# A change to a kernel

A Trainium2 kernel in Tile for eight cores. Each change is traced through the code before it is run; then its result is given, and at the end why.

## The inputs

From the reference program:

~~~python
kernel_name = 'mk_decoder_preln_d1_seqx_r4_e6a87b'
~~~

The reference program's inputs, by name, type and shape, before any split over the cores:

~~~text
x: bfloat16 [4, 512, 512]
ctx_2048: bfloat16 [4, 512, 512]
L0_attn_Wk: bfloat16 [512, 512]
L0_attn_Wv: bfloat16 [512, 512]
L0_attn_Wr: bfloat16 [512, 512]
L0_attn_Wo: bfloat16 [512, 512]
L0_attn_tm_k: bfloat16 [1, 1, 512]
L0_attn_tm_v: bfloat16 [1, 1, 512]
L0_attn_tm_r: bfloat16 [1, 1, 512]
L0_attn_time_decay: bfloat16 [512]
L0_attn_time_first: bfloat16 [512]
L0_attn_ln_g: bfloat16 [512]
L0_attn_ln_b: bfloat16 [512]
L0_xattn_w: bfloat16 [512]
L0_xattn_u: bfloat16 [512]
L0_ffn_gate_w: bfloat16 [1408, 512]
L0_ffn_up_w: bfloat16 [1408, 512]
L0_ffn_down_w: bfloat16 [512, 1408]
L0_ffn_gate_s: bfloat16 [1408]
L0_ffn_up_s: bfloat16 [1408]
L0_ffn_down_s: bfloat16 [512]
~~~

## The kernel

This version passes the check below. Parts that the changes do not touch are left out, as marked.

~~~python
import numpy as np
from concourse import mybir
import concourse.bass as bass
from concourse import masks
A = mybir.AluOpType
F = mybir.ActivationFunctionType
F32 = mybir.dt.float32
BF = mybir.dt.bfloat16
GROUPS = [list(range(8))]
P, C, T, NJ, H = 128, 4, 256, 11, 128
IS, IH, HS = 176, 88, 64
EPS = 1e-5
BIG = 1.0e38
SHIFT = 20.0
def input_shard_spec():
    tok = (("core_a", "core_b"), "hbm", None)
    every = ("core_a", "core_b", "hbm")
    return {"x": tok, "ctx_2048": tok, "L0_ffn_gate_w": (every, None), "L0_ffn_up_w": (every, None),
            "L0_ffn_down_w": (every, None), "L0_ffn_gate_s": (every,), "L0_ffn_up_s": (every,),
            "L0_ffn_down_s": (every,)}
def kernel(tc, ins, outs):
    nc = tc.nc
    ve, sc, gp, pe, sp = nc.vector, nc.scalar, nc.gpsimd, nc.tensor, nc.sync
# ... lines 24 to 30 left out
    iota = nc.inline_tensor(np.tile(np.concatenate([np.arange(T), np.arange(H - 1, -1, -1)]).astype(np.float32), (P, 1)), name="step_table")
    with tc.sbuf_pool(name="sb", bufs=1) as sb, \
            tc.psum_pool(name="bk", bufs=5) as bkp, tc.psum_pool(name="tp", bufs=2) as tpp, tc.psum_pool(name="jk", bufs=1) as jkp, \
            tc.manual_schedule():
        shared = {"y2": "kb", "rd2": "rd", "e1": "d1", "e1v": "d2", "x2": "s1", "z3": "kbu",
                  "k2": "PL", "xc3": "xc1", "sq3": "sq1", "hdn": "nWk", "sg": "nWv", "ev": "xx", "dgc": "nWr", "rowmax": "mn", "junk2": "rl", "G": "xmWr", "wv2": "nWk", "lnd": "nWo",
                  "or10": "tWk", "or11": "tWv"}
        def bank(shape=(P, C, H), dt=F32):
            return bkp.tile(list(shape), dt, name="bk", tag="bk")
        def tp(shape, dt):
            return tpp.tile(list(shape), dt, name="tp", tag="tp")
        def st(shape, dt, name, tag=None):
            return sb.tile(list(shape), dt, name=name, tag=tag or shared.get(name, name))
        hsl = [slice(0, H), slice(H, T)]
        jkw = st([P, 512], BF, "jkw")
        jk = jkp.tile([P, 512], F32, name="jk")
        gp.memset(jkw[:], 0.0)
        def keep_warm(n):
            for _ in range(n):
                pe.matmul(jk[:], jkw[:, 0:P], jkw[:], start=True, stop=True)
        def exchange(dst, src):
            with tc.collective(replica_groups=GROUPS, shared_outs=[dst[:]], sems=1) as cc:
                n = cc.remote_dma_broadcast_einops(dst[:], src, remote_sem=cc.sems[0], repeat="R p f -> S p R f")
                cc.wait_inc(cc.sems[0], n, acquire=[dst[:]])
        xt = st([P, 2, 512], BF, "xt")
        xv = ins["x"][0].rearrange("(a p) d -> a p d", p=P)
        wn = {n: st([P, C, 512], BF, "n" + n) for n in ("Wk", "Wv", "Wr", "Wo")}
        def wload(n):
            sp.dma_start(out=wn[n][:], in_=ins["L0_attn_" + n].rearrange("(m p) d -> p m d", p=P))
# ... lines 60 to 65 left out
        def pload(eng, i):
            eng.dma_start(out=pr2[4 * i:4 * i + 4, :], in_=ins[names[i]].rearrange("(c p) -> c p", p=P))
# ... lines 68 to 70 left out
        ct = st([P, 2, 512], BF, "ct")
        gsn = st([IH, 2, 512], BF, "gsn")
        usn = st([IH, 2, 512], BF, "usn")
        dsn = st([HS, NJ * P], BF, "dsn")
        sp.dma_start(out=xt[:, 0, :], in_=xv[0])
        sc.dma_start(out=xt[:, 1, :], in_=xv[1])
# ... lines 77 to 84 left out
        sc.dma_start(out=par[:], in_=table[bass.ds(pid_a, 1), :, :].rearrange("a p f -> (a p) f"))
        sp.dma_start(out=steps[:], in_=iota[:, :])
        slot = (ve.partition_id() // 2) * 2
        ident = st([P, P], BF, "ident")
        ones = st([P, P], BF, "ones")
        eps = st([P, 1], F32, "eps")
        nhalf = st([P, 1], F32, "nhalf")
# ... lines 92 to 99 left out
        warm = st([P, 1], F32, "warm")
        sc.activation(warm[:], zero[:], F.Exp)
        bst = st([P, 2, 6], F32, "bst")
        mv = st([P, 2, 2], F32, "mv")
        v0 = st([P, 2], F32, "v0")
        rs0 = st([P, 2], F32, "rs0")
        xn = st([P, 2, 512], BF, "xn")
        tm = st([P, 12], F32, "tm")
        tmi = st([P, 2 * C], F32, "tmi")
        keep_warm(8)
        tp1 = bank([P, 12], BF)
        pe.transpose(tp1[:], pr1[:], ident[0:12, 0:12])
        sc.copy(tm[:], tp1[:])
        for a in range(2):
            ve.bn_stats(bst[:, a, :], xt[:, a, :])
            ve.bn_aggr(mv[:, a, :], bst[:, a, :])
            ve.tensor_scalar(v0[:, a:a + 1], mv[:, a, 1:2], EPS, None, A.add)
            gp.tensor_tensor(rs0[:, a:a + 1], v0[:, a:a + 1], nhalf[:], A.pow)
        nmu = st([P, 2], F32, "nmu")
        for a in range(2):
            ve.tensor_scalar(xn[:, a, :], xt[:, a, :], mv[:, a, 0:1], rs0[:, a:a + 1], A.subtract, A.mult)
            if a == 0:
                ve.tensor_scalar(tmi[:], tm[:, 0:2 * C], -1.0, 1.0, A.mult, A.add)
                ve.tensor_scalar(nmu[:], mv[:, :, 0], -1.0, None, A.mult)
        ptx = [bank([P, C, H], BF), bank([P, C, H], BF)]
        def xtrans(a):
            for c in range(C):
                pe.transpose(ptx[a][:, c, :], xn[:, a, c * P:(c + 1) * P], ident[:])
        wt = {n: st([P, C, 512], BF, "t" + n) for n in ("Wk", "Wv", "Wr", "Wo")}
        def wtrans(n, h):
            pt = tp([P, 2, 512], BF)
            for q in range(2):
                c = 2 * h + q
                for m in range(C):
                    pe.transpose(pt[:, q, m * P:(m + 1) * P], wn[n][:, m, c * P:(c + 1) * P], ident[:])
            return pt
        def wevac(n, h, pt, copy):
            copy(wt[n][:, 2 * h:2 * h + 2, :], pt[:])
        xx = st([P, C, T], BF, "xx")
        xs = st([P, C, T], BF, "xs")
        hs = st([P, C], BF, "hs")
        hr = st([P, 8, C], BF, "hr")
        diff = st([P, C, T], BF, "diff")
        xtrans(0)
        ve.tensor_copy(xx[:, :, hsl[0]], ptx[0][:])
        ve.tensor_copy(xs[:, :, 1:H + 1], ptx[0][:])
        xtrans(1)
        ve.tensor_copy(hs[:], ptx[1][:, :, H - 1])
        ve.tensor_copy(xx[:, :, hsl[1]], ptx[1][:])
        ve.tensor_copy(xs[:, :, H + 1:T], ptx[1][:, :, 0:H - 1])
        exchange(hr, hs[:])
        gp.memset(wn["Wr"][0:1, 0, 0:2], 0.0)
        gp.memset(wn["Wo"][0:1, 0, 0:2], 0.0)
        gp.memset(gsn[0:1, 0, 0:2], 0.0)
        gp.memset(ct[0:1, 0, 0:2], 0.0)
        wload("Wr")
        wload("Wo")
        sp.dma_start(out=gsn[:], in_=ins["L0_ffn_gate_w"].rearrange("(a p) d -> p a d", p=IH))
        sp.dma_start(out=usn[:], in_=ins["L0_ffn_up_w"].rearrange("(a p) d -> p a d", p=IH))
        sp.dma_start(out=dsn[:], in_=ins["L0_ffn_down_w"][:, :])
        sp.dma_start(out=ct[:], in_=ins["ctx_2048"][0].rearrange("(a p) d -> p a d", p=P))
        wk2 = st([P, C, 512], BF, "wk2")
        wv2 = st([P, C, 512], BF, "wv2")
        pq = st([P, 20], F32, "pq")
        fs = st([P, 5], F32, "fs")
        tp2 = bank([P, 25], BF)
        pe.transpose(tp2[:, 0:20], pr2[:], ident[0:20, 0:20])
        pe.transpose(tp2[0:IH, 20:24], pr3[:], ident[0:4, 0:4])
        pe.transpose(tp2[0:HS, 24:25], pr4[:], ident[0:1, 0:1])
        def ctrans(n, c, new):
            pt = new([P, 512], BF)
            for m in range(C):
                pe.transpose(pt[:, m * P:(m + 1) * P], wn[n][:, m, c * P:(c + 1) * P], ident[:])
            return pt
        def ve_scale(dst, c, pt, sk, o):
            ve.tensor_scalar(dst[:, c, :], pt[:], sk[:, o + c:o + c + 1], None, A.mult)
        def sc_scale(dst, c, pt, sk, o):
            sc.mul(dst[:, c, :], pt[:], sk[:, o + c:o + c + 1])
        kps = [bank([P, 2, T]), bank([P, 2, T])]
        def kmm(ps, w, rhs, c, first, last, ms=range(C)):
            for m in ms:
                pe.matmul(ps[m // 2][:, m % 2, :], w[:, c, m * P:(m + 1) * P], rhs[:, c, :], start=first and m % 2 == 0, stop=last and m % 2 == 1)
# ... lines 182 to 189 left out
        sc_scale(wk, 3, pk[3], tm, 0)
        ve_scale(wk2, 0, pk[0], tmi, 0)
        sc_scale(wk2, 2, pk[2], tmi, 0)
        ve_scale(wk2, 1, pk[1], tmi, 0)
        ve_scale(wk2, 3, pk[3], tmi, 0)
        ve.tensor_scalar(xs[:, :, 0], hr[:, bass.ds(slot, 1), :].rearrange("p a f -> p (a f)"), par[:, 0:1], None, A.mult)
        for c in order:
            kmm(kps, wk, xx, c, c == 0, False)
        pw = {0: ctrans("Wv", 0, tp), 1: ctrans("Wv", 1, tp)}
        sc.copy(pq[:], tp2[:, 0:20])
        sc.copy(fs[0:IH, 0:4], tp2[0:IH, 20:24])
        sc.copy(fs[0:HS, 4:5], tp2[0:HS, 24:25])
        wv = wt["Wv"]
        ve_scale(wv, 0, pw[0], tm, 4)
        ve_scale(wv2, 0, pw[0], tmi, 4)
        sc_scale(wv, 1, pw[1], tm, 4)
        def prms(n, k=C):
            return pq[:, col[n]:col[n] + k]
        kb = st([P, C, T], BF, "kb")
        for m2 in range(2):
            for i, c in enumerate((0, 1, 3, 2)):
                kmm(kps, wk2, xs, c, False, i == 3, (2 * m2, 2 * m2 + 1))
        xm = {"Wr": st([P, C, T], BF, "xmWr")}
        gp.tensor_tensor(diff[:], xx[:], xs[:], A.subtract)
        hgb = st([P, 2 * C], F32, "hgb")
        uu = st([P, 2, C], F32, "uu")
        ew = st([P, C], F32, "ew")
        eu = st([P, C], F32, "eu")
        G = st([P, C, T], BF, "G")
        Gr = st([P, C, H], BF, "Gr")
        g128 = st([P, C], F32, "g128")
        def wcol(c):
            return pq[:, col["xattn_w"] + c:col["xattn_w"] + c + 1]
        vps = [bank([P, 2, T]), bank([P, 2, T])]
        kmm(vps, wv, xx, 0, True, False)
        sc.copy(kb[:, 0:2, :], kps[0][:])
        sc_scale(wv2, 1, pw[1], tmi, 4)
        sc.copy(kb[:, 2:4, :], kps[1][:])
        kmm(vps, wv2, xs, 0, False, False)
        kmm(vps, wv, xx, 1, False, False)
        kmm(vps, wv2, xs, 1, False, False)
        pw[2] = ctrans("Wv", 2, tp)
        pw[3] = ctrans("Wv", 3, tp)
        ve_scale(wv, 2, pw[2], tm, 4)
        ve_scale(wv2, 2, pw[2], tmi, 4)
        sc_scale(wv, 3, pw[3], tm, 4)
        sc_scale(wv2, 3, pw[3], tmi, 4)
        for c in (2, 3):
            kmm(vps, wv, xx, c, False, False)
            kmm(vps, wv2, xs, c, False, c == 3)
        wr = [wtrans("Wr", 0), wtrans("Wr", 1)]
        dgf = st([IH, 4, IH], BF, "dgf")
        gp.tensor_tensor(dgf[:], ident[0:IH, 0:IH].unsqueeze(1).to_broadcast([IH, 4, IH]),
                         fs[0:IH, 0:4].unsqueeze(2).to_broadcast([IH, 4, IH]), A.mult)
        for c in range(C):
            gp.tensor_scalar(xm["Wr"][:, c, :], diff[:, c, :], tm[:, 8 + c:9 + c], 0.0, A.mult, A.add)
        def proj(n):
            ps = [bank([P, 2, T]), bank([P, 2, T])]
            for m in range(C):
                for c in range(C):
                    pe.matmul(ps[m // 2][:, m % 2, :], wt[n][:, c, m * P:(m + 1) * P], xm[n][:, c, :], start=c == 0, stop=c == C - 1)
            return ps
        PL = st([P, C, T], BF, "PL")
        for c in range(C):
            ve.tensor_tensor_scan(PL[:, c, :], zero[:, 0:1].to_broadcast([P, T]), kb[:, c, :], -BIG, A.add, A.max)
        mE = st([P, C], F32, "mE")
        mR = st([P, 8, C], F32, "mR")
        nmE = st([P, C], F32, "nmE")
        ve.tensor_copy(mE[:], PL[:, :, T - 1])
        ve.tensor_scalar(nmE[:], PL[:, :, T - 1], -1.0, None, A.mult)
        exchange(mR, mE[:])
        gp.tensor_tensor(xm["Wr"][:], xm["Wr"][:], xs[:], A.add)
        kbu = st([P, C, T], BF, "kbu")
        gp.tensor_tensor(kbu[:], kb[:], prms("attn_time_first").unsqueeze(2).to_broadcast([P, C, T]), A.add)
        vb = st([P, C, T], BF, "vb")
        ve.tensor_scalar(uu[:, 0, :], prms("xattn_u"), -60.0, 85.0, A.max, A.min)
        ve.tensor_scalar(hgb[:], pq[:, col["attn_ln_g"]:col["attn_ln_g"] + 2 * C], 0.5, None, A.mult)
        ve.tensor_scalar(uu[:, 1, :], uu[:, 0, :], 0.0, 0.5, A.max, A.mult)
        wevac("Wr", 0, wr[0], ve.tensor_copy)
        ve.tensor_scalar(uu[:, 1, :], uu[:, 1, :], -SHIFT, None, A.add)
        wsum = st([P, C], F32, "wsum")
        wmean = st([P, C], F32, "wmean")
        woc = st([P, C, 512], BF, "woc")
        def wo_unit(h):
            pt = wtrans("Wo", h)
            for q in range(2):
                c = 2 * h + q
                sc.activation(wt["Wo"][:, c, :], pt[:, q, :], F.Copy, accum_out=wsum[:, c:c + 1])
        f2l = st([P, C, T], BF, "f2l")
        cE = st([P, 2, C], F32, "cE")
        cR = st([P, 8, 2 * C], F32, "cR")
        junk = st([P, C, T], BF, "junk", "xmWk")
        for c in range(C):
            sc.activation(f2l[:, c, :], kb[:, c, :], F.Exp, bias=nmE[:, c:c + 1], accum_out=cE[:, 1, c:c + 1])
        for m2 in range(2):
            sc.copy(vb[:, 2 * m2:2 * m2 + 2, :], vps[m2][:])
        wevac("Wr", 1, wr[1], sc.copy)
        dgd = st([HS, HS], BF, "dgd")
        gp.tensor_tensor(dgd[:], ident[0:HS, 0:HS], fs[0:HS, 4:5].to_broadcast([HS, HS]), A.mult)
        gl, ul, dl = st([P, C, IS], BF, "gl"), st([P, C, IS], BF, "ul"), st([P, NJ, HS], BF, "dl")
        def share(src, dst, o):
            for h in range(2):
                pt = tp([P, 2, IS], F32)
                for q in range(2):
                    c = 2 * h + q
                    for a in range(2):
                        pe.matmul(pt[:, q, a * IH:(a + 1) * IH], src[:, a, c * P:(c + 1) * P], dgf[:, o + a, :], start=True, stop=True)
                sc.copy(dst[:, 2 * h:2 * h + 2, :], pt[:])
        def share_down():
            for j0, j1 in ((0, 8), (8, NJ)):
                pt = tp([P, j1 - j0, HS], F32)
                for j in range(j0, j1):
                    pe.matmul(pt[:, j - j0, :], dsn[:, j * P:(j + 1) * P], dgd[:], start=True, stop=True)
                sc.copy(dl[:, j0:j1, :], pt[:])
        def share_g():
            share(gsn, gl, 0)
            share(usn, ul, 2)
        rps = proj("Wr")
        mc = st([P, C], F32, "mc")
        ve.tensor_scalar(mc[:], mR[:, bass.ds(slot, 1), :].rearrange("p a f -> p (a f)"), par[:, 0:1], par[:, 2:3], A.mult, A.add)
        PP = st([P, C, T], BF, "PP")
        PS1 = st([P, C, T], BF, "PS1")
        for c in range(C):
            ve.tensor_scalar(PP[:, c, :], PL[:, c, :], mc[:, c:c + 1], None, A.max)
        ve.tensor_copy(PS1[:, :, 0], mc[:])
        d2 = st([P, C, T], BF, "d2")
        ve.tensor_tensor(d2[:], kb[:], PP[:], A.subtract)
        ve.tensor_copy(PS1[:, :, 1:T], PP[:, :, 0:T - 1])
        f2 = st([P, C, T], BF, "f2")
        sc.activation(f2[:], d2[:], F.Exp)
        d1 = st([P, C, T], BF, "d1")
        ve.tensor_tensor(d1[:], PS1[:], PP[:], A.subtract)
        f1 = st([P, C, T], BF, "f1")
        sc.activation(f1[:], d1[:], F.Exp)
        share_g()
        s1 = st([P, C, T], BF, "s1")
        for c in range(C):
            ve.tensor_tensor_reduce(out=junk[:, c, :], in0=f2l[:, c, :], in1=vb[:, c, :], scale=1.0, scalar=0.0,
                                    op0=A.mult, op1=A.add, accum_out=cE[:, 0, c:c + 1])
        exchange(cR, cE[:].rearrange("p a c -> p (a c)"))
        ve.tensor_tensor(s1[:], kbu[:], PS1[:], A.subtract)
        f2v = st([P, C, T], BF, "f2v")
        rl = st([P, C, T], BF, "rl")
        mn = st([P, C, T], BF, "mn")
        ve.tensor_tensor(f2v[:], f2[:], vb[:], A.mult)
        ve.tensor_scalar(mn[:], s1[:], 0.0, None, A.min)
        ve.tensor_scalar(rl[:], s1[:], 0.0, None, A.max)
        th = st([P, C, T], BF, "th")
        eb = st([P, C, T], BF, "eb")
        ea = st([P, C, T], BF, "ea")
        sc.activation(eb[:], mn[:], F.Exp)
        sc.activation(ea[:], rl[:], F.Exp, scale=-1.0)
        for m2 in range(2):
            sc.activation(th[:, 2 * m2:2 * m2 + 2, :], rps[m2][:], F.Tanh, scale=0.5)
        sc.preload_act_table_set("natural_log_exp_and_others")
        ev = st([P, C, T], BF, "ev")
        gT, uT, dT = st([P, C, 8, IS], BF, "gT"), st([P, C, 8, IS], BF, "uT"), st([P, 8, NJ, HS], BF, "dT")
        xcen = st([P, 2, 512], BF, "xcen")
        def gather(dst, src):
            with tc.collective(replica_groups=GROUPS, shared_outs=[dst[:]], sems=1) as cc:
                inc = sum(cc.remote_dma_broadcast_einops(dst[:, c, :, :], src[:, c, :], remote_sem=cc.sems[0], repeat="R p i -> S p R i")
                          for c in range(C))
                cc.wait_inc(cc.sems[0], inc, acquire=[dst[:]])
        gather(gT, gl)
        sc.activation(eu[:], uu[:, 0, :], F.Exp)
        deu = st([P, C, P], BF, "deu")
        gp.tensor_tensor(deu[:], ident[:].unsqueeze(1).to_broadcast([P, C, P]), eu[:].unsqueeze(2).to_broadcast([P, C, P]), A.mult)
        for a in range(2):
            gp.tensor_scalar(xcen[:, a, :], xt[:, a, :], 1.0, nmu[:, a:a + 1], A.mult, A.add)
        for h in range(2):
            gp.tensor_tensor(ev[:, :, hsl[h]], eb[:, :, hsl[h]], vb[:, :, hsl[h]], A.mult)
        ab0 = st([P, 2 * C], F32, "ab0")
        cs = cR[:, bass.ds(slot, 1), :].rearrange("p a f -> p (a f)")
        AA = st([P, C, T + 2], BF, "AA")
        BB = st([P, C, T + 2], BF, "BB")
        ve.tensor_scalar(ab0[:], cs, par[:, 0:1], None, A.mult)
        ve.tensor_scalar(ab0[:, C:], ab0[:, C:], par[:, 1:2], None, A.add)
        ve.tensor_copy(AA[:, :, 0], ab0[:, 0:C])
        ve.tensor_copy(BB[:, :, 0], ab0[:, C:])
        def scan1(S, val, o, h):
            for c in range(C):
                init = ab0[:, o + c:o + c + 1] if h == 0 else S[:, c, H:H + 1]
                ve.tensor_tensor_scan(S[:, c, 1 + h * H:1 + h * H + H], f1[:, c, hsl[h]], val[:, c, hsl[h]], init, A.mult, A.add)
        gr = st([P, C, T], BF, "gr")
        br = st([P, C, T], BF, "br")
        gp.tensor_scalar(br[:, 0, :], th[:, 0, :], hgb[:, C:C + 1], hgb[:, C:C + 1], A.mult, A.add)
        for c in range(1, C):
            gp.tensor_scalar(br[:, c, :], th[:, c, :], hgb[:, C + c:C + c + 1], hgb[:, C + c:C + c + 1], A.mult, A.add)
        gather(uT, ul)
        for c in range(C):
            gp.tensor_scalar(gr[:, c, :], th[:, c, :], hgb[:, c:c + 1], hgb[:, c:c + 1], A.mult, A.add)
        def center_wo():
            gp.tensor_scalar(wmean[:], wsum[:], -1.0 / 512.0, 0.0, A.mult, A.add)
            for c in range(C):
                gp.tensor_scalar(woc[:, c, :], wt["Wo"][:, c, :], 1.0, wmean[:, c:c + 1], A.mult, A.add)
        y = st([P, C, T], BF, "y")
        den = st([P, C, T], BF, "den")
        num = st([P, C, T], BF, "num")
        lnd = st([P, C, T], F32, "lnd")
        rd = st([P, C, T], BF, "rd")
        pden, pnum = [None] * 2, [None] * 2
        def den1(h):
            ve.tensor_tensor(den[:, :, hsl[h]], ea[:, :, hsl[h]], BB[:, :, hsl[h]], A.mult)
            pden[h] = bank()
            for c in range(C):
                pe.matmul(pden[h][:, c, :], ident[:], eb[:, c, hsl[h]], start=True, stop=False)
                pe.matmul(pden[h][:, c, :], ident[:], den[:, c, hsl[h]], start=False, stop=True)
            sc.activation(lnd[:, :, hsl[h]], pden[h][:], F.Ln)
            sc.activation(rd[:, :, hsl[h]], lnd[:, :, hsl[h]], F.Exp, scale=-1.0)
        def num1(h):
            ve.tensor_tensor(num[:, :, hsl[h]], ea[:, :, hsl[h]], AA[:, :, hsl[h]], A.mult)
            pnum[h] = bank()
            for c in range(C):
                pe.matmul(pnum[h][:, c, :], ident[:], ev[:, c, hsl[h]], start=True, stop=False)
                pe.matmul(pnum[h][:, c, :], ident[:], num[:, c, hsl[h]], start=False, stop=True)
        def y1(h):
            ve.tensor_tensor(y[:, :, hsl[h]], pnum[h][:], rd[:, :, hsl[h]], A.mult)
        class Norm:
            def __init__(self, src, name):
                self.src = src
                self.xc = st([P, C, T], BF, "xc" + name)
                self.sq = st([P, C, T], BF, "sq" + name)
                self.lv = st([P, T], F32, "lv" + name)
                self.rs = st([P, 1, T], BF, "rs" + name)
                self.ps = [None, None]
            def mean(self, h):
                self.ps[h] = bank([P, 2, H])
                for c in range(C):
                    pe.matmul(self.ps[h][:, 0, :], ones[:], self.src[:, c, hsl[h]], start=c == 0, stop=c == C - 1)
            def center(self, h):
                s = hsl[h]
                ve.tensor_tensor(self.xc[:, :, s], self.src[:, :, s], self.ps[h][:, 0:1, :].to_broadcast([P, C, H]), A.subtract)
            def var(self, h):
                s = hsl[h]
                ve.tensor_tensor(self.sq[:, :, s], self.xc[:, :, s], self.xc[:, :, s], A.mult)
                if self.ps[h] is None:
                    self.ps[h] = bank([P, 2, H])
                for c in range(C):
                    pe.matmul(self.ps[h][:, 1, :], ones[:], self.sq[:, c, s], start=c == 0, stop=c == C - 1)
                sc.activation(self.lv[:, s], self.ps[h][:, 1, :], F.Ln, bias=eps[:])
                sc.activation(self.rs[:, 0, s], self.lv[:, s], F.Exp, scale=-0.5)
            def var_pool(self, h):
                s = hsl[h]
                ve.tensor_tensor(self.sq[:, :, s], self.xc[:, :, s], self.xc[:, :, s], A.mult)
                for c in range(C):
                    pe.matmul(self.ps[h][:, 1, :], ones[:], self.sq[:, c, s], start=c == 0, stop=c == C - 1)
                ve.tensor_scalar(self.lv[:, s], self.ps[h][:, 1, :], EPS, None, A.add)
                gp.tensor_tensor(self.rs[:, 0, s], self.lv[:, s], nhalf[:].to_broadcast([P, H]), A.pow)
            def rsb(self, h):
                return self.rs[:, :, hsl[h]].to_broadcast([P, C, H])
        n1 = Norm(y, "1")
        n2 = Norm(None, "2")
        rw = st([P, C, T], BF, "rw")
        x1 = st([P, C, T], BF, "x1")
        x1p, x1c = [None, None], [None, None]
        def x1start(h, lst, w, xr, ps):
            lst[h] = ps
            for m in range(C):
                pe.matmul(lst[h][:, m, :], xr[:, h, m * P:(m + 1) * P], ident[:], start=m == 0, stop=False)
                for c in range(C):
                    pe.matmul(lst[h][:, m, :], w[:, c, m * P:(m + 1) * P], br[:, c, hsl[h]], start=False, stop=False)
        def x1end(h, lst, w):
            for m in range(C):
                for c in range(C):
                    pe.matmul(lst[h][:, m, :], w[:, c, m * P:(m + 1) * P], rw[:, c, hsl[h]], start=False, stop=m == C - 1 and c == C - 1)
        def gain(h):
            ve.tensor_tensor(rw[:, :, hsl[h]], n1.xc[:, :, hsl[h]], gr[:, :, hsl[h]], A.mult)
        def rw1(h):
            s = hsl[h]
            ve.tensor_tensor(rw[:, :, s], rw[:, :, s], n1.rsb(h), A.mult)
            x1end(h, x1c, woc)
            sc.copy(n2.xc[:, :, s], x1c[h][:])
        k2 = st([P, C, T], BF, "k2")
        def kk(h):
            ve.tensor_tensor(k2[:, :, hsl[h]], n2.xc[:, :, hsl[h]], n2.rsb(h), A.mult)
        v2 = st([P, C, T], BF, "v2")
        def exchange_dt():
            with tc.collective(replica_groups=GROUPS, shared_outs=[dT[:]], sems=1) as cc:
                n = cc.remote_dma_broadcast_einops(dT[:].rearrange("p r j i -> p r (j i)"), dl[:].rearrange("p j i -> p (j i)"),
                                                   remote_sem=cc.sems[0], repeat="R p i -> S p R i")
                cc.wait_inc(cc.sems[0], n, acquire=[dT[:]])
        scan1(BB, f2, C, 0)
        den1(0)
        wo_unit(0)
        wo_unit(1)
        share_down()
        center_wo()
        exchange_dt()
        scan1(AA, f2v, 0, 0)
        num1(0)
        scan1(BB, f2, C, 1)
        y1(0)
        n1.mean(0)
        den1(1)
        scan1(AA, f2v, 0, 1)
        n1.center(0)
        num1(1)
        n1.var(0)
        gain(0)
        x1start(0, x1c, woc, xcen, bank())
        y1(1)
        n1.mean(1)
        ptc = tp([P, C, T], BF)
        for a in range(2):
            for c in range(C):
                pe.transpose(ptc[:, c, a * P:(a + 1) * P], ct[:, a, c * P:(c + 1) * P], ident[:])
        sc.copy(v2[:], ptc[:])
        sc.activation(ew[:], prms("xattn_w"), F.Exp)
        rw1(0)
        n1.center(1)
        n1.var(1)
        x1start(1, x1c, woc, xcen, bank())
        gain(1)
        n2.var(0)
        rw1(1)
        kk(0)
        m2E = st([P, 2, C], F32, "m2E")
        m2x = st([P, C], F32, "m2x")
        m2R = st([P, 8, C], F32, "m2R")
        b1 = st([P, 2, C], F32, "b1")
        e1 = st([P, C, T], BF, "e1")
        e1v = st([P, C, T], BF, "e1v")
        PQ = [[st([P, C, H + 2], BF, "PQ%d%d" % (i, h)) for h in range(2)] for i in range(2)]
        for i in range(2):
            gp.memset(PQ[i][0][:, :, 0:1], 0.0)
        rowmax = st([P, C, H], BF, "rowmax")
        def kmax(h, dst):
            ve.tensor_tensor(rowmax[:, :, 0:64], k2[:, :, h * H:h * H + 64], k2[:, :, h * H + 64:h * H + H], A.max)
            ve.tensor_tensor(rowmax[:, :, 64:96], rowmax[:, :, 0:32], rowmax[:, :, 32:64], A.max)
            ve.tensor_reduce(dst, rowmax[:, :, 64:96], mybir.AxisListType.X, A.max)
        def bias2(h):
            ve.scalar_tensor_tensor(b1[:, h, :], m2E[:, h, :], -1.0, uu[:, 1, :], A.mult, A.subtract)
        def e2(h):
            for c in range(C):
                sc.activation(e1[:, c, hsl[h]], k2[:, c, hsl[h]], F.Exp, bias=b1[:, h, c:c + 1])
        def ev2(h):
            ve.tensor_tensor(e1v[:, :, hsl[h]], e1[:, :, hsl[h]], v2[:, :, hsl[h]], A.mult)
        def scan2(i, h):
            E = (e1v, e1)[i]
            for c in range(C):
                init = 0.0 if h == 0 else PQi[:, i, c:c + 1]
                ve.tensor_tensor_scan(PQ[i][h][:, c, 1:H + 1], ew[:, c:c + 1].to_broadcast([P, H]), E[:, c, hsl[h]], init, A.mult, A.add)
# ... lines 532 to 537 left out
        def pe2(i, h):
            n2p[i][h] = bank()
            for c in range(C):
                pe.matmul(n2p[i][h][:, c, :], deu[:, c, :], (e1v, e1)[i][:, c, hsl[h]], start=c == 0, stop=False)
                pe.matmul(n2p[i][h][:, c, :], ident[:], PQ[i][h][:, c, 0:H], start=False, stop=False)
        kmax(0, m2E[:, 0, :])
        bias2(0)
        e2(0)
        n2.var(1)
        sc.activation(g128[:], prms("xattn_w"), F.Exp, scale=float(H))
        for h in range(2):
            x1start(h, x1p, wt["Wo"], xt, tp([P, C, H], F32))
            x1end(h, x1p, wt["Wo"])
        scan2(1, 0)
        ev2(0)
        kk(1)
# ... lines 554 to 558 left out
        dmab = st([P, C], F32, "dmab")
        ve.tensor_tensor(dmab[:], m2E[:, 0, :], m2E[:, 1, :], A.subtract)
        sc.activation(fab[:], dmab[:], F.Exp)
        for c in range(C):
            sc.activation(Gr[:, c, :], rsteps, F.Exp, scale=wcol(c))
        for h in range(2):
            sc.copy(x1[:, :, hsl[h]], x1p[h][:])
        scan2(0, 0)
        pe2(1, 0)
        pe2(0, 0)
        for i in range(2):
            ve.tensor_tensor(PQi[:, i, :], PQ[i][0][:, :, H], fab[:], A.mult)
        ev2(1)
        junk2 = st([P, C, H], BF, "junk2")
        for i in range(2):
            for c in range(C):
# ... lines 575 to 591 left out
        def carry(h):
            for i in range(2):
                ve.scalar_tensor_tensor(pqc[:, h, i, :], pq2R[:, bass.ds(slot, 1), i * C:(i + 1) * C].rearrange("p a f -> p (a f)"),
                                        par[:, 0:1], fac[:, h, :], A.mult, A.mult)
        dgc = st([P, 2, 2, C, P], BF, "dgc")
        x2 = st([P, C, T], BF, "x2")
        y2 = st([P, C, T], BF, "y2")
        lnd2 = st([P, C, T], F32, "lnd2", "lnd")
        rd2 = st([P, C, T], BF, "rd2")
        def fix_den(h):
            for c in range(C):
                sc.mul(dgc[:, h, 1, c, :], ident[:], pqc[:, h, 1, c:c + 1])
                pe.matmul(n2p[1][h][:, c, :], dgc[:, h, 1, c, :], G[:, c, hsl[h]], start=False, stop=c == C - 1)
            sc.activation(lnd2[:, :, hsl[h]], n2p[1][h][:], F.Ln)
            sc.activation(rd2[:, :, hsl[h]], lnd2[:, :, hsl[h]], F.Exp, scale=-1.0)
        def fix_num(h):
            for c in range(C):
                ve.tensor_scalar(dgc[:, h, 0, c, :], ident[:], pqc[:, h, 0, c:c + 1], None, A.mult)
                pe.matmul(n2p[0][h][:, c, :], dgc[:, h, 0, c, :], G[:, c, hsl[h]], start=False, stop=c == C - 1)
        n3 = Norm(x2, "3")
        z3 = st([P, C, T], BF, "z3")
        def yy(h):
            s = hsl[h]
            ve.tensor_tensor(y2[:, :, s], n2p[0][h][:], rd2[:, :, s], A.mult)
        def xx2(h):
            s = hsl[h]
            ve.tensor_tensor(x2[:, :, s], y2[:, :, s], x1[:, :, s], A.add)
            n3.mean(h)
        def zz(h):
            ve.tensor_tensor(z3[:, :, hsl[h]], n3.xc[:, :, hsl[h]], n3.rsb(h), A.mult)
        keep_warm(6)
        carry(0)
        fix_den(0)
        fix_num(0)
# ... lines 626 to 639 left out
        hdn = st([P, NJ, T], BF, "hdn")
        sg = st([P, NJ, T], BF, "sg")
        groups = ((0, 4), (4, 8), (8, NJ))
        def gateup(a, g):
            s = hsl[a]
            j0, j1 = groups[g]
            k = j1 - j0
            bks = []
            held[a, g] = bks
            for w in (gT, uT):
                bkt = bank()
                for j in range(j0, j1):
                    for c in range(C):
                        pe.matmul(bkt[:, j - j0, :], w[:, c, :, :].rearrange("p r i -> p (r i)")[:, j * P:(j + 1) * P], z3[:, c, s], start=c == 0, stop=c == C - 1)
                bks.append(bkt)
        def act(a, g):
            s = hsl[a]
            j0, j1 = groups[g]
            k = j1 - j0
            bks = held[a, g]
            sc.activation(sg[:, j0:j1, s], bks[0][:, 0:k, :], F.Silu)
            ve.tensor_tensor(hdn[:, j0:j1, s], bks[1][:, 0:k, :], sg[:, j0:j1, s], A.mult)
        held = {}
        def down(a, cut):
            s = hsl[a]
            w = 512 // cut
            outc = [st([P, 8, w], BF, "or%d%d" % (a, b)) for b in range(cut)]
            with tc.collective(replica_groups=GROUPS, shared_outs=[o[:] for o in outc], sems=cut) as cc:
                inc = []
                for b in range(cut):
                    op = tp([P, w], F32)
                    for c in range(b * C // cut, (b + 1) * C // cut):
                        pe.matmul(op[:, c * P - b * w:(c + 1) * P - b * w], x2[:, c, s], ident[:], start=c == b * C // cut, stop=False)
                    for j in range(NJ):
                        pe.matmul(op[:], hdn[:, j, s], dT[:, b * 8 // cut:(b + 1) * 8 // cut, j, :], start=False, stop=j == NJ - 1)
                    ob = st([P, w], BF, "ob%d%d" % (a, b))
                    ve.tensor_copy(ob[:], op[:])
                    inc.append(cc.remote_dma_broadcast_einops(outc[b][:], ob[:], remote_sem=cc.sems[b], repeat="R p f -> S p R f"))
                for b in range(cut):
                    cc.wait_inc(cc.sems[b], inc[b], acquire=[outc[b][:]])
            dst = outs[0][:, :, :].flatten().rearrange("(r a p b d) -> a b p r d", r=8, a=2, p=P, b=cut)
            for b in range(cut):
                sp.dma_start(out=dst[a, b], in_=outc[b][:])
        gateup(0, 0)
        yy(1)
        xx2(1)
        act(0, 0)
        n3.center(1)
        gateup(0, 1)
        n3.var_pool(1)
        act(0, 1)
        gateup(0, 2)
        zz(1)
        act(0, 2)
        down(0, 1)
        for g in range(3):
            gateup(1, g)
            act(1, g)
        down(1, 2)
~~~

## The check

Each version is built for the chip and then run in the instruction-level simulator with its race detector on. The run must end, and the outputs must be finite and agree with the reference within bounds. A version can fail by a data race, a semaphore race, a deadlock, NaN or inf, wrong values, a read of memory that it has not written, or a refusal by the build. The simulator fills memory that was never written with NaN and refuses most reads of bytes that still belong to an earlier tile. Tile gives a tile its slot at its first write; tiles of one tag take their slots in the order in which the code first writes them, while other ready work may be reordered; a deadlock over slots is found when the kernel is built. The race detector takes semaphore waits and drains, with what follows from them, as order. Queue order serves between TensorE's matmuls and transposes, except in the row-tile case below; on another engine it does not order a compute instruction's write after an earlier compute instruction's read, whatever the distance. It also counts as data races, when nothing orders them, two engines on one PSUM bank and 32-partition quadrant, reads included; two matmuls from different row tiles of one tiling mode into one bank and quadrant; and two Pool instructions in which different Q7 cores both read or both write the same 16 partitions, the cores being counted from each operand's start partition. A wait on an engine's compute instruction covers its earlier compute instructions. Most reads of SBUF or PSUM bytes last written under another tensor's name are refused, padding included.

## Change 1, to the kernel above

~~~diff
--- before.py
+++ after.py
@@ -33,7 +33,7 @@
             tc.psum_pool(name="bk", bufs=5) as bkp, tc.psum_pool(name="tp", bufs=2) as tpp, tc.psum_pool(name="jk", bufs=1) as jkp, \
             tc.manual_schedule():
         shared = {"y2": "kb", "rd2": "rd", "e1": "d1", "e1v": "d2", "x2": "s1", "z3": "kbu",
-                  "k2": "PL", "xc3": "xc1", "sq3": "sq1", "hdn": "nWk", "sg": "nWv", "ev": "xx", "dgc": "nWr", "rowmax": "mn", "junk2": "rl", "G": "xmWr", "wv2": "nWk", "lnd": "nWo",
+                  "k2": "PL", "xc3": "xc1", "sq3": "sq1", "hdn": "nWk", "sg": "nWv", "ev": "xx", "dgc": "nWr", "rowmax": "mn", "junk2": "rl", "G": "xmWr", "lnd": "nWv2",
                   "or10": "tWk", "or11": "tWv"}
         def bank(shape=(P, C, H), dt=F32):
             return bkp.tile(list(shape), dt, name="bk", tag="bk")
@@ -105,7 +105,7 @@
         rs0 = st([P, 2], F32, "rs0")
         xn = st([P, 2, 512], BF, "xn")
         tm = st([P, 12], F32, "tm")
-        tmi = st([P, 2 * C], F32, "tmi")
+        tmi = st([P, 3 * C], F32, "tmi")
         keep_warm(8)
         tp1 = bank([P, 12], BF)
         pe.transpose(tp1[:], pr1[:], ident[0:12, 0:12])
@@ -119,8 +119,12 @@
         for a in range(2):
             ve.tensor_scalar(xn[:, a, :], xt[:, a, :], mv[:, a, 0:1], rs0[:, a:a + 1], A.subtract, A.mult)
             if a == 0:
-                ve.tensor_scalar(tmi[:], tm[:, 0:2 * C], -1.0, 1.0, A.mult, A.add)
+                ve.tensor_scalar(tmi[:], tm[:], -1.0, 1.0, A.mult, A.add)
                 ve.tensor_scalar(nmu[:], mv[:, :, 0], -1.0, None, A.mult)
+        xcen = st([P, 2, 512], BF, "xcen")
+        def xcenter(a):
+            gp.tensor_scalar(xcen[:, a, :], xt[:, a, :], 1.0, nmu[:, a:a + 1], A.mult, A.add)
+        xcenter(0)
         ptx = [bank([P, C, H], BF), bank([P, C, H], BF)]
         def xtrans(a):
             for c in range(C):
@@ -139,7 +143,11 @@
         xs = st([P, C, T], BF, "xs")
         hs = st([P, C], BF, "hs")
         hr = st([P, 8, C], BF, "hr")
-        diff = st([P, C, T], BF, "diff")
+        xm = {n: [st([P, C, T], BF, "m%d%s" % (i, n)) for i in range(2)] for n in ("Wv", "Wr")}
+        def mix(n, i, o):
+            src, scale = ((xx, tm), (xs, tmi))[i]
+            for c in range(C):
+                gp.tensor_scalar(xm[n][i][:, c, :], src[:, c, :], scale[:, o + c:o + c + 1], 0.0, A.mult, A.add)
         xtrans(0)
         ve.tensor_copy(xx[:, :, hsl[0]], ptx[0][:])
         ve.tensor_copy(xs[:, :, 1:H + 1], ptx[0][:])
@@ -157,9 +165,10 @@
         sp.dma_start(out=gsn[:], in_=ins["L0_ffn_gate_w"].rearrange("(a p) d -> p a d", p=IH))
         sp.dma_start(out=usn[:], in_=ins["L0_ffn_up_w"].rearrange("(a p) d -> p a d", p=IH))
         sp.dma_start(out=dsn[:], in_=ins["L0_ffn_down_w"][:, :])
+        xcenter(1)
+        mix("Wv", 0, 4)
         sp.dma_start(out=ct[:], in_=ins["ctx_2048"][0].rearrange("(a p) d -> p a d", p=P))
         wk2 = st([P, C, 512], BF, "wk2")
-        wv2 = st([P, C, 512], BF, "wv2")
         pq = st([P, 20], F32, "pq")
         fs = st([P, 5], F32, "fs")
         tp2 = bank([P, 25], BF)
@@ -195,22 +204,20 @@
         ve.tensor_scalar(xs[:, :, 0], hr[:, bass.ds(slot, 1), :].rearrange("p a f -> p (a f)"), par[:, 0:1], None, A.mult)
         for c in order:
             kmm(kps, wk, xx, c, c == 0, False)
-        pw = {0: ctrans("Wv", 0, tp), 1: ctrans("Wv", 1, tp)}
+        mix("Wv", 1, 4)
+        mix("Wr", 0, 8)
+        wv = [wtrans("Wv", 0), wtrans("Wv", 1)]
         sc.copy(pq[:], tp2[:, 0:20])
         sc.copy(fs[0:IH, 0:4], tp2[0:IH, 20:24])
         sc.copy(fs[0:HS, 4:5], tp2[0:HS, 24:25])
-        wv = wt["Wv"]
-        ve_scale(wv, 0, pw[0], tm, 4)
-        ve_scale(wv2, 0, pw[0], tmi, 4)
-        sc_scale(wv, 1, pw[1], tm, 4)
+        wevac("Wv", 0, wv[0], ve.tensor_copy)
+        wevac("Wv", 1, wv[1], sc.copy)
         def prms(n, k=C):
             return pq[:, col[n]:col[n] + k]
         kb = st([P, C, T], BF, "kb")
         for m2 in range(2):
             for i, c in enumerate((0, 1, 3, 2)):
                 kmm(kps, wk2, xs, c, False, i == 3, (2 * m2, 2 * m2 + 1))
-        xm = {"Wr": st([P, C, T], BF, "xmWr")}
-        gp.tensor_tensor(diff[:], xx[:], xs[:], A.subtract)
         hgb = st([P, 2 * C], F32, "hgb")
         uu = st([P, 2, C], F32, "uu")
         ew = st([P, C], F32, "ew")
@@ -220,35 +227,22 @@
         g128 = st([P, C], F32, "g128")
         def wcol(c):
             return pq[:, col["xattn_w"] + c:col["xattn_w"] + c + 1]
-        vps = [bank([P, 2, T]), bank([P, 2, T])]
-        kmm(vps, wv, xx, 0, True, False)
+        sc.activation(ew[:], prms("xattn_w"), F.Exp)
         sc.copy(kb[:, 0:2, :], kps[0][:])
-        sc_scale(wv2, 1, pw[1], tmi, 4)
         sc.copy(kb[:, 2:4, :], kps[1][:])
-        kmm(vps, wv2, xs, 0, False, False)
-        kmm(vps, wv, xx, 1, False, False)
-        kmm(vps, wv2, xs, 1, False, False)
-        pw[2] = ctrans("Wv", 2, tp)
-        pw[3] = ctrans("Wv", 3, tp)
-        ve_scale(wv, 2, pw[2], tm, 4)
-        ve_scale(wv2, 2, pw[2], tmi, 4)
-        sc_scale(wv, 3, pw[3], tm, 4)
-        sc_scale(wv2, 3, pw[3], tmi, 4)
-        for c in (2, 3):
-            kmm(vps, wv, xx, c, False, False)
-            kmm(vps, wv2, xs, c, False, c == 3)
         wr = [wtrans("Wr", 0), wtrans("Wr", 1)]
+        wevac("Wr", 0, wr[0], sc.copy)
+        wevac("Wr", 1, wr[1], sc.copy)
         dgf = st([IH, 4, IH], BF, "dgf")
         gp.tensor_tensor(dgf[:], ident[0:IH, 0:IH].unsqueeze(1).to_broadcast([IH, 4, IH]),
                          fs[0:IH, 0:4].unsqueeze(2).to_broadcast([IH, 4, IH]), A.mult)
-        for c in range(C):
-            gp.tensor_scalar(xm["Wr"][:, c, :], diff[:, c, :], tm[:, 8 + c:9 + c], 0.0, A.mult, A.add)
         def proj(n):
             ps = [bank([P, 2, T]), bank([P, 2, T])]
-            for m in range(C):
+            for i in range(2):
                 for c in range(C):
-                    pe.matmul(ps[m // 2][:, m % 2, :], wt[n][:, c, m * P:(m + 1) * P], xm[n][:, c, :], start=c == 0, stop=c == C - 1)
+                    kmm(ps, wt[n], xm[n][i], c, i == 0 and c == 0, i == 1 and c == C - 1)
             return ps
+        vps = proj("Wv")
         PL = st([P, C, T], BF, "PL")
         for c in range(C):
             ve.tensor_tensor_scan(PL[:, c, :], zero[:, 0:1].to_broadcast([P, T]), kb[:, c, :], -BIG, A.add, A.max)
@@ -258,34 +252,39 @@
         ve.tensor_copy(mE[:], PL[:, :, T - 1])
         ve.tensor_scalar(nmE[:], PL[:, :, T - 1], -1.0, None, A.mult)
         exchange(mR, mE[:])
-        gp.tensor_tensor(xm["Wr"][:], xm["Wr"][:], xs[:], A.add)
+        mix("Wr", 1, 8)
+        rps = proj("Wr")
         kbu = st([P, C, T], BF, "kbu")
         gp.tensor_tensor(kbu[:], kb[:], prms("attn_time_first").unsqueeze(2).to_broadcast([P, C, T]), A.add)
         vb = st([P, C, T], BF, "vb")
         ve.tensor_scalar(uu[:, 0, :], prms("xattn_u"), -60.0, 85.0, A.max, A.min)
         ve.tensor_scalar(hgb[:], pq[:, col["attn_ln_g"]:col["attn_ln_g"] + 2 * C], 0.5, None, A.mult)
         ve.tensor_scalar(uu[:, 1, :], uu[:, 0, :], 0.0, 0.5, A.max, A.mult)
-        wevac("Wr", 0, wr[0], ve.tensor_copy)
         ve.tensor_scalar(uu[:, 1, :], uu[:, 1, :], -SHIFT, None, A.add)
-        wsum = st([P, C], F32, "wsum")
         wmean = st([P, C], F32, "wmean")
+        wmeanb = st([P, C], BF, "wmeanb")
         woc = st([P, C, 512], BF, "woc")
+        def wo_mean():
+            pm = bank([P, C])
+            for c in range(C):
+                for m in range(C):
+                    pe.matmul(pm[:, c:c + 1], wn["Wo"][:, m, c * P:(c + 1) * P], ones[:, 0:1], start=c == 0 and m == 0, stop=c == C - 1 and m == C - 1)
+            sc.mul(wmean[:], pm[:], -1.0)
+            sc.copy(wmeanb[:], pm[:])
         def wo_unit(h):
             pt = wtrans("Wo", h)
             for q in range(2):
                 c = 2 * h + q
-                sc.activation(wt["Wo"][:, c, :], pt[:, q, :], F.Copy, accum_out=wsum[:, c:c + 1])
+                sc.activation(woc[:, c, :], pt[:, q, :], F.Identity, bias=wmean[:, c:c + 1])
         f2l = st([P, C, T], BF, "f2l")
         cE = st([P, 2, C], F32, "cE")
         cR = st([P, 8, 2 * C], F32, "cR")
-        junk = st([P, C, T], BF, "junk", "xmWk")
+        junk = st([P, C, T], BF, "junk", "xs")
         for c in range(C):
             sc.activation(f2l[:, c, :], kb[:, c, :], F.Exp, bias=nmE[:, c:c + 1], accum_out=cE[:, 1, c:c + 1])
         for m2 in range(2):
             sc.copy(vb[:, 2 * m2:2 * m2 + 2, :], vps[m2][:])
-        wevac("Wr", 1, wr[1], sc.copy)
         dgd = st([HS, HS], BF, "dgd")
-        gp.tensor_tensor(dgd[:], ident[0:HS, 0:HS], fs[0:HS, 4:5].to_broadcast([HS, HS]), A.mult)
         gl, ul, dl = st([P, C, IS], BF, "gl"), st([P, C, IS], BF, "ul"), st([P, NJ, HS], BF, "dl")
         def share(src, dst, o):
             for h in range(2):
@@ -304,7 +303,7 @@
         def share_g():
             share(gsn, gl, 0)
             share(usn, ul, 2)
-        rps = proj("Wr")
+        wo_mean()
         mc = st([P, C], F32, "mc")
         ve.tensor_scalar(mc[:], mR[:, bass.ds(slot, 1), :].rearrange("p a f -> p (a f)"), par[:, 0:1], par[:, 2:3], A.mult, A.add)
         PP = st([P, C, T], BF, "PP")
@@ -321,7 +320,6 @@
         ve.tensor_tensor(d1[:], PS1[:], PP[:], A.subtract)
         f1 = st([P, C, T], BF, "f1")
         sc.activation(f1[:], d1[:], F.Exp)
-        share_g()
         s1 = st([P, C, T], BF, "s1")
         for c in range(C):
             ve.tensor_tensor_reduce(out=junk[:, c, :], in0=f2l[:, c, :], in1=vb[:, c, :], scale=1.0, scalar=0.0,
@@ -337,26 +335,21 @@
         th = st([P, C, T], BF, "th")
         eb = st([P, C, T], BF, "eb")
         ea = st([P, C, T], BF, "ea")
+        for m2 in range(2):
+            sc.activation(th[:, 2 * m2:2 * m2 + 2, :], rps[m2][:], F.Tanh, scale=0.5)
         sc.activation(eb[:], mn[:], F.Exp)
         sc.activation(ea[:], rl[:], F.Exp, scale=-1.0)
-        for m2 in range(2):
-            sc.activation(th[:, 2 * m2:2 * m2 + 2, :], rps[m2][:], F.Tanh, scale=0.5)
         sc.preload_act_table_set("natural_log_exp_and_others")
         ev = st([P, C, T], BF, "ev")
         gT, uT, dT = st([P, C, 8, IS], BF, "gT"), st([P, C, 8, IS], BF, "uT"), st([P, 8, NJ, HS], BF, "dT")
-        xcen = st([P, 2, 512], BF, "xcen")
         def gather(dst, src):
             with tc.collective(replica_groups=GROUPS, shared_outs=[dst[:]], sems=1) as cc:
                 inc = sum(cc.remote_dma_broadcast_einops(dst[:, c, :, :], src[:, c, :], remote_sem=cc.sems[0], repeat="R p i -> S p R i")
                           for c in range(C))
                 cc.wait_inc(cc.sems[0], inc, acquire=[dst[:]])
-        gather(gT, gl)
         sc.activation(eu[:], uu[:, 0, :], F.Exp)
         deu = st([P, C, P], BF, "deu")
-        gp.tensor_tensor(deu[:], ident[:].unsqueeze(1).to_broadcast([P, C, P]), eu[:].unsqueeze(2).to_broadcast([P, C, P]), A.mult)
-        for a in range(2):
-            gp.tensor_scalar(xcen[:, a, :], xt[:, a, :], 1.0, nmu[:, a:a + 1], A.mult, A.add)
-        for h in range(2):
+        def evh(h):
             gp.tensor_tensor(ev[:, :, hsl[h]], eb[:, :, hsl[h]], vb[:, :, hsl[h]], A.mult)
         ab0 = st([P, 2 * C], F32, "ab0")
         cs = cR[:, bass.ds(slot, 1), :].rearrange("p a f -> p (a f)")
@@ -372,19 +365,14 @@
                 ve.tensor_tensor_scan(S[:, c, 1 + h * H:1 + h * H + H], f1[:, c, hsl[h]], val[:, c, hsl[h]], init, A.mult, A.add)
         gr = st([P, C, T], BF, "gr")
         br = st([P, C, T], BF, "br")
-        gp.tensor_scalar(br[:, 0, :], th[:, 0, :], hgb[:, C:C + 1], hgb[:, C:C + 1], A.mult, A.add)
-        for c in range(1, C):
-            gp.tensor_scalar(br[:, c, :], th[:, c, :], hgb[:, C + c:C + c + 1], hgb[:, C + c:C + c + 1], A.mult, A.add)
-        gather(uT, ul)
-        for c in range(C):
-            gp.tensor_scalar(gr[:, c, :], th[:, c, :], hgb[:, c:c + 1], hgb[:, c:c + 1], A.mult, A.add)
-        def center_wo():
-            gp.tensor_scalar(wmean[:], wsum[:], -1.0 / 512.0, 0.0, A.mult, A.add)
-            for c in range(C):
-                gp.tensor_scalar(woc[:, c, :], wt["Wo"][:, c, :], 1.0, wmean[:, c:c + 1], A.mult, A.add)
+        def gains():
+            for c in range(C):
+                gp.tensor_scalar(br[:, c, :], th[:, c, :], hgb[:, C + c:C + c + 1], hgb[:, C + c:C + c + 1], A.mult, A.add)
+            for c in range(C):
+                gp.tensor_scalar(gr[:, c, :], th[:, c, :], hgb[:, c:c + 1], hgb[:, c:c + 1], A.mult, A.add)
         y = st([P, C, T], BF, "y")
-        den = st([P, C, T], BF, "den")
-        num = st([P, C, T], BF, "num")
+        den = st([P, C, T], BF, "den", "m1Wv")
+        num = st([P, C, T], BF, "num", "m0Wr")
         lnd = st([P, C, T], F32, "lnd")
         rd = st([P, C, T], BF, "rd")
         pden, pnum = [None] * 2, [None] * 2
@@ -428,20 +416,12 @@
                     pe.matmul(self.ps[h][:, 1, :], ones[:], self.sq[:, c, s], start=c == 0, stop=c == C - 1)
                 sc.activation(self.lv[:, s], self.ps[h][:, 1, :], F.Ln, bias=eps[:])
                 sc.activation(self.rs[:, 0, s], self.lv[:, s], F.Exp, scale=-0.5)
-            def var_pool(self, h):
-                s = hsl[h]
-                ve.tensor_tensor(self.sq[:, :, s], self.xc[:, :, s], self.xc[:, :, s], A.mult)
-                for c in range(C):
-                    pe.matmul(self.ps[h][:, 1, :], ones[:], self.sq[:, c, s], start=c == 0, stop=c == C - 1)
-                ve.tensor_scalar(self.lv[:, s], self.ps[h][:, 1, :], EPS, None, A.add)
-                gp.tensor_tensor(self.rs[:, 0, s], self.lv[:, s], nhalf[:].to_broadcast([P, H]), A.pow)
             def rsb(self, h):
                 return self.rs[:, :, hsl[h]].to_broadcast([P, C, H])
         n1 = Norm(y, "1")
         n2 = Norm(None, "2")
         rw = st([P, C, T], BF, "rw")
-        x1 = st([P, C, T], BF, "x1")
-        x1p, x1c = [None, None], [None, None]
+        x1c = [None, None]
         def x1start(h, lst, w, xr, ps):
             lst[h] = ps
             for m in range(C):
@@ -468,15 +448,22 @@
                 n = cc.remote_dma_broadcast_einops(dT[:].rearrange("p r j i -> p r (j i)"), dl[:].rearrange("p j i -> p (j i)"),
                                                    remote_sem=cc.sems[0], repeat="R p i -> S p R i")
                 cc.wait_inc(cc.sems[0], n, acquire=[dT[:]])
+        mu1 = st([P, 2], F32, "mu1")
+        def mu(h):
+            pm = bank([P, 1])
+            for i, t in enumerate((br, rw)):
+                for c in range(C):
+                    pe.matmul(pm[:], t[:, c, hsl[h]], wmeanb[:, c:c + 1], start=i == 0 and c == 0, stop=i == 1 and c == C - 1)
+            ve.tensor_tensor(mu1[:, h:h + 1], pm[:], nmu[:, h:h + 1], A.subtract)
+        evh(0)
+        evh(1)
+        gains()
         scan1(BB, f2, C, 0)
         den1(0)
+        scan1(AA, f2v, 0, 0)
+        num1(0)
         wo_unit(0)
         wo_unit(1)
-        share_down()
-        center_wo()
-        exchange_dt()
-        scan1(AA, f2v, 0, 0)
-        num1(0)
         scan1(BB, f2, C, 1)
         y1(0)
         n1.mean(0)
@@ -489,20 +476,25 @@
         x1start(0, x1c, woc, xcen, bank())
         y1(1)
         n1.mean(1)
-        ptc = tp([P, C, T], BF)
-        for a in range(2):
-            for c in range(C):
-                pe.transpose(ptc[:, c, a * P:(a + 1) * P], ct[:, a, c * P:(c + 1) * P], ident[:])
-        sc.copy(v2[:], ptc[:])
-        sc.activation(ew[:], prms("xattn_w"), F.Exp)
+        share(gsn, gl, 0)
+        gather(gT, gl)
         rw1(0)
         n1.center(1)
         n1.var(1)
+        share(usn, ul, 2)
+        gather(uT, ul)
         x1start(1, x1c, woc, xcen, bank())
         gain(1)
         n2.var(0)
+        ptc = tp([P, C, T], BF)
+        for a in range(2):
+            for c in range(C):
+                pe.transpose(ptc[:, c, a * P:(a + 1) * P], ct[:, a, c * P:(c + 1) * P], ident[:])
+        sc.copy(v2[:], ptc[:])
         rw1(1)
         kk(0)
+        gp.tensor_tensor(deu[:], ident[:].unsqueeze(1).to_broadcast([P, C, P]), eu[:].unsqueeze(2).to_broadcast([P, C, P]), A.mult)
+        gp.tensor_tensor(dgd[:], ident[0:HS, 0:HS], fs[0:HS, 4:5].to_broadcast([HS, HS]), A.mult)
         m2E = st([P, 2, C], F32, "m2E")
         m2x = st([P, C], F32, "m2x")
         m2R = st([P, 8, C], F32, "m2R")
@@ -546,8 +538,8 @@
         n2.var(1)
         sc.activation(g128[:], prms("xattn_w"), F.Exp, scale=float(H))
         for h in range(2):
-            x1start(h, x1p, wt["Wo"], xt, tp([P, C, H], F32))
-            x1end(h, x1p, wt["Wo"])
+            mu(h)
+        share_down()
         scan2(1, 0)
         ev2(0)
         kk(1)
@@ -561,8 +553,6 @@
         sc.activation(fab[:], dmab[:], F.Exp)
         for c in range(C):
             sc.activation(Gr[:, c, :], rsteps, F.Exp, scale=wcol(c))
-        for h in range(2):
-            sc.copy(x1[:, :, hsl[h]], x1p[h][:])
         scan2(0, 0)
         pe2(1, 0)
         pe2(0, 0)
@@ -615,10 +605,11 @@
             ve.tensor_tensor(y2[:, :, s], n2p[0][h][:], rd2[:, :, s], A.mult)
         def xx2(h):
             s = hsl[h]
-            ve.tensor_tensor(x2[:, :, s], y2[:, :, s], x1[:, :, s], A.add)
+            ve.tensor_tensor(x2[:, :, s], y2[:, :, s], n2.xc[:, :, s], A.add)
             n3.mean(h)
         def zz(h):
             ve.tensor_tensor(z3[:, :, hsl[h]], n3.xc[:, :, hsl[h]], n3.rsb(h), A.mult)
+        exchange_dt()
         keep_warm(6)
         carry(0)
         fix_den(0)
@@ -673,7 +664,7 @@
                     for j in range(NJ):
                         pe.matmul(op[:], hdn[:, j, s], dT[:, b * 8 // cut:(b + 1) * 8 // cut, j, :], start=False, stop=j == NJ - 1)
                     ob = st([P, w], BF, "ob%d%d" % (a, b))
-                    ve.tensor_copy(ob[:], op[:])
+                    ve.tensor_scalar(ob[:], op[:], mu1[:, a:a + 1], None, A.add)
                     inc.append(cc.remote_dma_broadcast_einops(outc[b][:], ob[:], remote_sem=cc.sems[b], repeat="R p f -> S p R f"))
                 for b in range(cut):
                     cc.wait_inc(cc.sems[b], inc[b], acquire=[outc[b][:]])
@@ -683,13 +674,13 @@
         gateup(0, 0)
         yy(1)
         xx2(1)
-        act(0, 0)
         n3.center(1)
         gateup(0, 1)
-        n3.var_pool(1)
-        act(0, 1)
+        n3.var(1)
+        act(0, 0)
         gateup(0, 2)
         zz(1)
+        act(0, 1)
         act(0, 2)
         down(0, 1)
         for g in range(3):
~~~

### Trace

1. Hunks in diff order.
- `shared`: `wv2` dropped, `lnd` moves from tag `nWo` to `nWv2`.
- `tmi` grows to 12 columns, and its producer reads all of `tm`.
- `xcen` moves up, written by `xcenter(0)` and `xcenter(1)` on Pool.
- `diff` goes. `xm` becomes four tiles `m0Wv`, `m1Wv`, `m0Wr`, `m1Wr`, written by `mix`.
- `Wv` is transposed unscaled through two `tp` banks. `ew` moves earlier. `proj` uses `kmm` over two mixed inputs.
- `wo_mean` takes a `bk` bank and writes `wmean`, `wmeanb`; `wo_unit` writes `woc` directly.
- `junk` goes on tag `xs`, `den` on `m1Wv`, `num` on `m0Wr`.
- `share`, `gather`, `share_down`, `exchange_dt`, `deu`, `dgd`, `ptc` move later; `th` moves earlier.
- `x1`, `x1p`, `var_pool` go; `mu` takes a `bk` bank and writes `mu1`. `xx2` adds `n2.xc`, and `down` adds `mu1`.
- The tail issues `act(0, 0)` after `n3.var(1)`.

2. Is the mixing algebra preserved? `tm` has 12 written columns, so `tmi[:]` = 1 − tm is fully written. Before, `xmWr` = (xx − xs)·tm + xs; now the sum over i gives W·(xx·tm) + W·(xs·tmi), the same. Offsets are 4 for v and 8 for r, so the last index is 11, inside 12. For v the scale moves from weight columns to input rows; both index the input channel (partition, c). Equal.

3. Does a mix read unwritten bytes? `mix("Wv", 0, 4)` reads `xx` after both halves are copied. `mix("Wv", 1, 4)` follows `ve.tensor_scalar(xs[:, :, 0], ...)`, which fills column 0; columns 1..255 came earlier. `xcenter(0)` follows `nmu`, written from both columns of `mv`. Closed.

4. Accumulation flags in `proj`. For bank 0, i=0, c=0: m=0 has start=True and clears the bank's bits; m=1 has start=False and finds them clear, so it overwrites. At i=0, c=2, all matmuls accumulate. At i=1, c=3 stop falls on m=1 and m=3. The tile is 2·256·4 = 2048 bytes, one bank, and the Trainium skill's PSUM page describes exactly this one-start idiom for disjoint columns. Closed.

5. `wo_mean`: lhsT is `wn["Wo"][:, m, c*P:(c+1)*P]` with output rows as K, the moving operand is `ones[:, 0:1]`, and output lands on input channel p. 16 matmuls, start only at the first; columns 1..3 are overwritten at m=0 because their bits are clear, then added to. The fill of `ones` is in a left-out line, but `Norm.center` subtracts its product as a mean, so it is 1/512. That agrees with the old −wsum/512. `wmean` is −mean and `F.Identity` with that bias yields centered rows, so `woc` is as before. `wmeanb` is +mean.

6. Is the residual still right? `n2.xc` = xcen + woc·(br+rw), so x1 = n2.xc + mu with mu = mean(xt) + wmeanb·(br+rw), one number per token. `mu` takes lhsT `t[:, c, hsl[h]]` (K = channel, M = 128 tokens) and writes [token, 1]. `pm − nmu` is pm + mean(xt). `mu(0)` and `mu(1)` come after `rw1(1)`, so `rw` holds its final product. Norm 3 subtracts the channel mean, so dropping mu from `x2` does not change `z3`. In `down`, `op` has tokens on partitions, and half a adds `mu1[:, a:a + 1]`. Each token gets mu once. Is `n2.xc` still alive at `xx2`? Tag `xc2` has no other user (`xc3` maps to `xc1`). Closed.

7. Reused tags. `junk` on `xs`: the last reads of `xs` are `kmm(kps, wk2, xs, ...)` and `mix("Wr", 1, 8)`, both issued earlier and waiting on nothing `junk` produces. `den` on `m1Wv` follows the `proj("Wv")` reads, `num` on `m0Wr` the `proj("Wr")` reads; each half is written before PE reads that half. `lnd` must leave `nWo` because `wo_unit` reads `wn["Wo"]` after `den1(0)`; it did, and `nWv2` has no other tenant. `G` keeps `xmWr` alone. `wt["Wo"]` is now never written or read, so by the first-write rule it takes no slot.

8. `tp`, two slots, from Wv0 on: Wv0, Wv1, Wr0, Wr1, Wo0, Wo1, share(gsn) two, share(usn) two, ptc, share_down two, then `op` in `down`. Wr0 waits for the `wevac("Wv", 0, ...)` on Vector, Wr1 for the Scalar one. Scalar issues that evacuation before the `kb` copies, and both precede the Wr evacuations; PE needs nothing later. Share(gsn) waits for `wo_unit`'s Identity ops, which need `wmean`, issued long before. `ptc` waits for the share(usn) copies, already ahead on Scalar. No cycle.

9. `bk`, five slots. With vps 2 and rps 2, `wo_mean` takes a fifth; kps are freed by the `kb` copies ahead. `pden[0]` needs a vps slot, freed by the `vb` copies. `den1(1)`/`num1(1)` bring pden0, pnum0, n1.ps0, pden1, pnum1; x1c0 reuses pden0, read by Ln earlier. `mu` banks are freed by a Vector subtract issued before `scan2(1, 0)`. Closed.

10. Tail: can the later `act(0, 0)` starve PE? At `gateup(0, 1)` the live tiles are two of `gateup(0, 0)`, n3.ps1 and two new ones: five, provided `n2p[0][1]` is freed by `yy(1)`, issued before. `n3.var(1)` uses the existing ps1. `gateup(0, 2)` then waits for `act(0, 0)`: its Silu sits on Scalar behind Ln/Exp of `var(1)`, whose matmuls are on PE before `gateup(0, 2)`. It gets through, with no slot to spare.

11. Pool order. `evh` and `gains` need eb, vb, th and hgb. rps needs `mix("Wr", 1, 8)`, before them. The gathers follow `share`, whose results come from Scalar; `deu`, `dgd` and the PQ memsets follow, and `share_down` on PE waits for `dgd` without the gathers needing `share_down`. `exchange_dt` follows `share_down` and precedes `down`. All cores run the same order, each collective with its own `cc.sems`. New Pool operands are all SBUF and start at partition 0, so each Q7 core keeps its own 16 partitions.

12. Engine rules: `ve.tensor_scalar(ob[:], op[:], mu1[...])` and the `mu1` subtract have one PSUM tensor input each; writes go to SBUF. Scalar alone reads `wo_mean`'s bank after PE. Space: four mix tiles add 8 KiB and `lnd` 4 KiB; `diff`, `junk`'s tag, `den`, `num` and `x1` give back 10 KiB. Growth is small.

13. `var_pool` is removed; the half-0 normalisation call sits in left-out lines 626 to 639, so whether it named `var_pool` cannot be seen, and no verdict rests on it.

14. Weighing: no fault stands. The riskiest new access is `wo_unit` reading `wn["Wo"]` after `lnd` is written, closed by `"lnd": "nWv2"`; next is the full set of five banks at `gateup(0, 1)`, closed by `yy(1)` ahead of it. The forecast is a pass.

Verdict before the run: it passes the check (chance of passing: 79 in 100).

### Result

The version passed the check.

## Why change 1 passed

A near version read memory that it had not written, or went out of bounds:

~~~text
concourse.bass_interp.WorkerFailure: Worker process crashed during simulation: 1 (exit code 1), 2 (exit code 1), 3 (exit code 1), 4 (exit code 1), 5 (exit code 1), 6 (exit code 1), 7 (exit code 1), 8 (exit code 1)
Worker 1 raised RuntimeError: Attempt to read data for sbuf tensor m1Wr_208 (id: 47) accessed memory that's uninitialized
(The other workers' errors are in this exception's `raised`, and on stderr.)
~~~

From that version to this one:

~~~diff
--- before.py
+++ after.py
@@ -34,5 +34,5 @@
             tc.manual_schedule():
         shared = {"y2": "kb", "rd2": "rd", "e1": "d1", "e1v": "d2", "x2": "s1", "z3": "kbu",
-                  "k2": "PL", "xc3": "xc1", "sq3": "sq1", "hdn": "nWk", "sg": "nWv", "ev": "xx", "dgc": "nWr", "rowmax": "mn", "junk2": "rl", "G": "m0Wv", "lnd": "tWk",
+                  "k2": "PL", "xc3": "xc1", "sq3": "sq1", "hdn": "nWk", "sg": "nWv", "ev": "xx", "dgc": "nWr", "rowmax": "mn", "junk2": "rl", "G": "xmWr", "lnd": "nWv2",
                   "or10": "tWk", "or11": "tWv"}
         def bank(shape=(P, C, H), dt=F32):
@@ -244,5 +244,4 @@
             return ps
         vps = proj("Wv")
-        rps = proj("Wr")
         PL = st([P, C, T], BF, "PL")
         for c in range(C):
@@ -255,4 +254,5 @@
         exchange(mR, mE[:])
         mix("Wr", 1, 8)
+        rps = proj("Wr")
         kbu = st([P, C, T], BF, "kbu")
         gp.tensor_tensor(kbu[:], kb[:], prms("attn_time_first").unsqueeze(2).to_broadcast([P, C, T]), A.add)
@@ -280,5 +280,5 @@
         cE = st([P, 2, C], F32, "cE")
         cR = st([P, 8, 2 * C], F32, "cR")
-        junk = st([P, C, T], BF, "junk", "xmWk")
+        junk = st([P, C, T], BF, "junk", "xs")
         for c in range(C):
             sc.activation(f2l[:, c, :], kb[:, c, :], F.Exp, bias=nmE[:, c:c + 1], accum_out=cE[:, 1, c:c + 1])
@@ -372,6 +372,6 @@
                 gp.tensor_scalar(gr[:, c, :], th[:, c, :], hgb[:, c:c + 1], hgb[:, c:c + 1], A.mult, A.add)
         y = st([P, C, T], BF, "y")
-        den = st([P, C, T], BF, "den")
-        num = st([P, C, T], BF, "num")
+        den = st([P, C, T], BF, "den", "m1Wv")
+        num = st([P, C, T], BF, "num", "m0Wr")
         lnd = st([P, C, T], F32, "lnd")
         rd = st([P, C, T], BF, "rd")
~~~

The place where this version could most easily have broken is the second mixed input of the receptance projection. `proj("Wr")` reads both `xm["Wr"][0]` and `xm["Wr"][1]`, and the latter, tile `m1Wr`, is written only by `mix("Wr", 1, 8)`. In this version that line stands directly before `rps = proj("Wr")`, so the matmuls of the second pass (i = 1) depend on the Pool writes and wait for them. Dependencies follow the order in which the code writes the accesses: a read written ahead of its producer has nothing to wait for.

The near version shows it. There `rps = proj("Wr")` followed `vps = proj("Wv")` at once, ahead of the `PL` scan, `exchange(mR, mE[:])` and `mix("Wr", 1, 8)`. The message reports that all eight workers crashed, and the one error it prints, from worker 1, names `m1Wr_208` as uninitialized, which is exactly the tile that only the later `mix` fills. The two hunks that move `rps` past the mix remove the fault.

The other hunks between the two versions change tags of `G`, `lnd`, `junk`, `den` and `num`. They do not write `m1Wr`, so they do not bear on this message.

On a chip. No chip run of this version is shown, and a pass in the simulator leaves that open.

The trace in hindsight. The forecast was right. Step 3 is the one that mattered, but it is incomplete: it asks "Does a mix read unwritten bytes?" for `xx`, `xs` and `nmu`, and never checks that `mix("Wr", 1, 8)` precedes `proj("Wr")`. Step 11's "rps needs `mix("Wr", 1, 8)`, before them" states the dependence but not the printed order that satisfies it. Step 14 names `wo_unit` and the five banks as riskiest; the near fault lay elsewhere.

Step 7 is false where it says that `lnd` must leave `nWo` because `wo_unit` reads `wn["Wo"]` after `den1(0)`: the kernel before the change has `"lnd": "nWo"` and also writes `den1(0)` ahead of `wo_unit(0)`, and it passes, so that order alone does not force the move. Step 14 repeats the error when it calls this access new.

Steps 5, 9, 10 and 13 lean partly on left-out lines; the pass settles them for the simulator.

To carry over. When a change splits an operand into several mixed tiles and moves the producer calls apart, check for each tile that its writing call is written before the matmul helper that reads it by name.
